# A change to a kernel

A Trainium2 kernel in Tile for eight cores. Each change is traced through the code before it is run; then its result is given, and at the end why.

## The inputs

From the reference program:

~~~python
kernel_name = 'mk_conv_attn_hybrid_d2_conv_nchw512_r2_37b21f'
~~~

The reference program's inputs, by name, type and shape, before any split over the cores:

~~~text
x: bfloat16 [16, 256, 32, 32]
L0_conv_Wq: bfloat16 [32, 256]
L0_conv_bq: bfloat16 [32]
L0_conv_Wk: bfloat16 [32, 256]
L0_conv_bk: bfloat16 [32]
L0_conv_Wv: bfloat16 [32, 256]
L0_conv_bv: bfloat16 [32]
L0_conv_Wo: bfloat16 [256, 32]
L0_conv_bo: bfloat16 [256]
L0_conv_gamma: bfloat16 [1]
L1_attn_K1_w: bfloat16 [256, 256]
L1_attn_K1_b: bfloat16 [256]
L1_attn_Q1_w: bfloat16 [256, 256]
L1_attn_K2_w: bfloat16 [256, 256]
L1_attn_K2_b: bfloat16 [256]
L1_attn_Q2_w: bfloat16 [256, 256]
L1_attn_V_w: bfloat16 [256, 256]
L1_attn_lambda_q1: bfloat16 [8, 1]
L1_attn_lambda_k1: bfloat16 [8, 1]
L1_attn_lambda_q2: bfloat16 [8, 1]
L1_attn_lambda_k2: bfloat16 [8, 1]
L1_attn_gn_w: bfloat16 [256]
L1_attn_gn_b: bfloat16 [256]
L1_attn_out_w: bfloat16 [256, 256]
L1_attn_out_b: bfloat16 [256]
L1_ffn_router: bfloat16 [256, 8]
L1_ffn_shared_gate: bfloat16 [256, 128]
L1_ffn_shared_up: bfloat16 [256, 128]
L1_ffn_shared_down: bfloat16 [128, 256]
L1_ffn_W_gate: bfloat16 [8, 256, 128]
L1_ffn_W_up: bfloat16 [8, 256, 128]
L1_ffn_W_down: bfloat16 [8, 128, 256]
~~~

## The kernel

This version passes the check below. Parts that the changes do not touch are left out, as marked.

~~~python
import concourse.bass as bass
from concourse import mybir
from concourse.kernels.custom_comms.operand import get_peer_info
from concourse.libnrt import PhysicalAddress
from concourse.replica_groups import logical_to_physical_core_id
BF = mybir.dt.bfloat16
F32 = mybir.dt.float32
I32 = mybir.dt.int32
AF = mybir.ActivationFunctionType
ALU = mybir.AluOpType
AX = mybir.AxisListType
NB = 2
C = 256
N = 1024
H = 8
E = 8
SCALE = 1.0 / (32.0 ** 0.5)
SAFE_SCORE = 60.0
def input_shard_spec():
    return {"x": (("core_a", "core_b", "hbm"), None, None, None)}
def kernel(tc, ins, outs):
    nc = tc.nc
    out = outs[0]
    V, S, G, T, D = nc.vector, nc.scalar, nc.gpsimd, nc.tensor, nc.sync
    from contextlib import ExitStack
    with ExitStack() as ctx:
        ctx.enter_context(nc.allow_low_precision(reason="bf16 activations"))
        W = ctx.enter_context(tc.tile_pool(name="w", bufs=1))
        A1 = ctx.enter_context(tc.tile_pool(name="act1", bufs=1))
        A2 = ctx.enter_context(tc.tile_pool(name="act2", bufs=2))
        P = ctx.enter_context(tc.tile_pool(name="ps", bufs=1, space=bass.MemoryType.PSUM))
        ET = mybir.EngineType
        with tc.manual_schedule(engines={ET.PE, ET.Activation, ET.DVE, ET.Pool}):
            body(tc, nc, ins, out, W, A1, A2, P, V, S, G, T, D)
def body(tc, nc, ins, out, W, A1, A2, P, V, S, G, T, D):
    cnt = [0]
    def nm(s):
        cnt[0] += 1
        return f"{s}{cnt[0]}"
    def wt(shape, dt=BF, name="w"):
        n = nm(name)
        return W.tile(shape, dt, name=n, tag=n)
    def psS():
        return P.tile([128, 1024], F32, name=nm("pS"), tag="S", bufs=3)
    fl = {"i": 0, "o": None, "hold": None}
    def psF():
        fl["i"] = fl["i"] ^ 1 if fl["o"] is None else fl["o"] ^ 1
        return P.tile([128, 512], F32, name=nm("pF"), tag=f"F{fl['i']}", bufs=1)[:]
    def psO():
        fl["o"] = (fl["i"] if fl["hold"] is None else fl["hold"]) ^ 1
        return P.tile([128, 512], F32, name=nm("pO"), tag=f"F{fl['o']}", bufs=1)
    def pieces(ps_fn, start=0, width=512):
        n = 512
        for c in range(0, width, n):
            yield ps_fn()[:, 0:n], slice(start + c, start + c + n)
# ... lines 56 to 66 left out
    def row_bcast(ap, n):
        return ap.rearrange("(o c) -> o c", o=1).to_broadcast([128, n])
# ... lines 69 to 81 left out
    def col2(name):
        t = wt([128, 2])
        D.dma_start(out=t[:], in_=ins[name].rearrange("(m p) -> p m", p=128))
        return t
    wn = {}
    def load_w(n):
        t = A2.tile([128, 2, 256], BF, name="wn" + n, tag="a", bufs=10)
        D.dma_start(out=t[:], in_=ins[f"L1_attn_{n}_w"].rearrange("(m p) c -> p m c", p=128))
        wn[n] = t
# ... lines 91 to 98 left out
    lam_in = wt([128, 4, 8])
    for i, n in enumerate(("q1", "k1", "q2", "k2")):
        D.dma_start(out=lam_in[:, i, :], in_=row_bcast(ins["L1_attn_lambda_" + n].rearrange("a b -> (a b)"), 8))
    xt1 = wt([128, 2, N], name="x")
# ... lines 103 to 116 left out
    G.memset(ident[:], 0.0)
    G.affine_select(out=ident[:], in_=ident[:], compare_op=ALU.not_equal, fill=1.0, base=0,
                    pattern=[[-1, 128]], channel_multiplier=1)
    cen = wt([128, 2, 256], name="cen")
# ... lines 121 to 140 left out
    def warm(n):
        if "t" not in wtile:
            wtile["t"] = P.tile([128, 512], F32, name=nm("pW"), tag="F1", bufs=1)
        for _ in range(n):
            T.matmul(wtile["t"][:], cen[:, 0, 0:128], cen[:].rearrange("p k c -> p (k c)"), start=True, stop=True)
    warm(13)
    pt = P.tile([128, 2048], BF, name="ptw", tag="S", bufs=3)
# ... lines 148 to 164 left out
    def prep_wo():
        pt = P.tile([128, 2048], BF, name="ptwo", tag="S", bufs=3)
        for m in range(2):
            T.transpose(pt[0:32, 128 * m:128 * m + 128], wo_n[:, m, :], ident[:])
        V.tensor_copy(woT[:], pt[0:32, 0:256].rearrange("p (m c) -> p m c", m=2))
        V.tensor_copy(wv32[:], wv_ext[:])
        V.tensor_reduce(womean[:], woTf, axis=AX.X, op=ALU.add)
        V.tensor_scalar(womean[:], womean[:], 1.0 / 256, None, ALU.mult)
        V.tensor_scalar(woTc[:], woTf, womean[:, 0:1], None, ALU.subtract)
        V.scalar_tensor_tensor(woTl[:], woTf, womean[:, 0:1], woTc[:], ALU.subtract, ALU.subtract)
# ... lines 175 to 178 left out
    def prep():
        for n in ("Q1", "K1", "V", "Q2", "K2", "out"):
            pt = psF().bitcast(BF) if n == "out" else psS()[:].bitcast(BF)
            for m in range(2):
                for k in range(2):
                    T.transpose(pt[:, 256 * k + 128 * m:256 * k + 128 * m + 128], wn[n][:, m, 128 * k:128 * k + 128], ident[:])
            t = wt([128, 2, 256], name="wT" + n)
            (V.tensor_copy if n == "out" else S.copy)(t[:], pt[:, 0:512].rearrange("p (k c) -> p k c", k=2))
            wT[n] = t
            yield
    def prep_lambda():
        l2 = wt([128, 2, 8], F32)
        lv = lam_in[:].rearrange("p (a b) h -> p a b h", b=2)
        V.tensor_tensor(l2[:], lv[:, :, 0, :], lv[:, :, 1, :], ALU.mult)
        S.activation(l2[:], l2[:], AF.Exp)
        V.tensor_tensor(neglam[:], l2[:, 1, :], l2[:, 0, :], ALU.subtract)
        V.tensor_scalar(neglam[:], neglam[:], -0.2, None, ALU.add)
    def prep_out():
        wom = wt([128, 2], F32)
        V.tensor_reduce(wom[:], wT["out"][:], axis=AX.X, op=ALU.add)
        V.tensor_scalar(wom[:], wom[:], 1.0 / 256, None, ALU.mult)
        for k in range(2):
            V.tensor_scalar(outTc[:, k, :], wT["out"][:, k, :], wom[:, k:k + 1], None, ALU.subtract)
        V.tensor_copy(outb32[:], outb[:])
        V.tensor_copy(outbc[:], center_cols(outb, psF))
        yield 0.0
    def small(shape, dt=F32, name="sm"):
        return A2.tile(shape, dt, name=nm(name), tag=name + "_" + "_".join(map(str, shape)) + str(dt), bufs=4)
    def center_cols(col, ps_fn):
        ps = ps_fn()
        for m in range(2):
            for k in range(2):
                T.matmul(ps[:, m:m + 1], cen[:, k, 128 * m:128 * m + 128], col[:, k:k + 1], start=(k == 0), stop=(k == 1))
        return ps[:, 0:2]
# ... lines 213 to 227 left out
    def tmp4(name):
        return A2.tile([128, 2, N], BF, name=nm(name), tag="tmp4", bufs=4)
    def ln_apply(tcen, dst, ps_fn, out):
        fill = ps_fn is psF
        sq = None if "sq" in out else tmp4("sq")
        def square(hf, m):
            sl = slice(512 * hf, 512 * hf + 512)
            if fill:
                G.tensor_tensor(sq[:, m, sl], tcen[:, m, sl], tcen[:, m, sl], ALU.mult)
            else:
                S.activation(sq[:, m, sl], tcen[:, m, sl], AF.Square)
        def inv_std(hs):
            n = 4 * len(hs)
            ps = ps_fn()
            for j in range(n):
                for k in range(2):
                    c = 512 * hs[0] + 128 * j
                    T.matmul(ps[:, j:j + 1], sq[:, k, c:c + 128], ones_col[:], start=(j == 0 and k == 0), stop=(j == n - 1 and k == 1), skip_group_check=True)
            r = rsqrt(ps[:, 0:n], n, 1e-5, None)
            hi = small([128, n], BF, name="rhi")
# ... lines 248 to 251 left out
        def scale(hf, hi, lo, j0):
            for pb, sl in pieces(ps_fn, 512 * hf):
                n = (sl.stop - sl.start) // 128
                for j in range(n):
                    o = pb[:, 128 * j:128 * j + 128]
                    jj = sl.start // 128 - j0 + j
                    T.matmul(o, hi[:, jj:jj + 1].to_broadcast([128, 128]), ident[:], start=True, stop=False, skip_group_check=True)
                    T.matmul(o, lo[:, jj:jj + 1].to_broadcast([128, 128]), ident[:], start=False, stop=True, skip_group_check=True)
                for m in range(2):
                    V.tensor_tensor(dst[:, m, sl], tcen[:, m, sl], pb, ALU.mult)
        if fill and "sq" not in out:
            for hf in range(2):
                for m in range(2):
                    square(hf, m)
            yield 5.4
        if fill or "sq" in out:
            if "sq" in out:
                sq = out["sq"]
# ... lines 270 to 272 left out
            for hf in range(2):
                scale(hf, hi, lo, 0)
                yield 0.4
        else:
            for m in range(2):
                square(0, m)
# ... lines 279 to 284 left out
            r, hi, lo = inv_std((1,))
            ps_fn = psF
            yield 3.0
            scale(1, hi, lo, 4)
            yield 0.4
    st = [dict() for _ in range(NB)]
    def stage_l0(b, ps_fn):
        x = x_sb[b]
        pk = ps_fn()
        for rr in range(4):
            for k in range(2):
                T.matmul(pk[:, 0:256], wkpad[:, k, rr, :], x[:, k, 256 * rr:256 * rr + 256], start=(rr == 0 and k == 0), stop=(rr == 3 and k == 1))
        kt = A2.tile([128, 8, 32], F32, name=nm("kt"), tag="kt")
        V.tensor_scalar(kt[:].rearrange("p j d -> p (j d)"), pk[:, 0:256], bk4[:, 0:1], None, ALU.add)
# ... lines 299 to 304 left out
        qt = A2.tile([128, 8, 32], F32, name=nm("qt"), tag="qt")
# ... lines 306 to 321 left out
        m1 = A2.tile([32, 257], BF, name=nm("m1"), tag="m1")
        m1l = A2.tile([32, 256], BF, name=nm("m1l"), tag="m1l")
# ... lines 324 to 331 left out
        wc = A2.tile([128, 2, 256], BF, name=nm("weffc"), tag="weffc", bufs=1)
        wcl = A2.tile([128, 2, 256], BF, name=nm("weffl"), tag="weffl", bufs=1)
        wp = A2.tile([128, 2, 256], BF, name=nm("weff"), tag="weff")
# ... lines 335 to 347 left out
        beff = A2.tile([128, 2], F32, name=nm("beff"), tag="beff")
# ... lines 349 to 355 left out
        tcn = A2.tile([128, 2, N], F32, name=nm("tcen"), tag="tcen")
        st[b].update(beff=beff, tcen=tcn)
        for hf in range(2):
            for m in range(2):
                ms = slice(128 * m, 128 * m + 128)
                for pc, sl in pieces(ps_fn, 512 * hf):
                    fl["hold"] = fl["i"]
                    for wi, w_ in enumerate((wc, wcl)):
                        for k in range(2):
                            T.matmul(pc, w_[:, k, ms], x[:, k, sl], start=(wi == 0 and k == 0), stop=(wi == 1 and k == 1))
                        if wi == 0 and ps_fn is psF:
                            yield 0.0
                    fl["hold"] = None
                    V.tensor_scalar(tcn[:, m, sl], pc, beffc[:, m:m + 1], None, ALU.add)
                    yield 0.0
        for k in range(2):
            ks = slice(128 * k, 128 * k + 128)
            pe = psF()[:, 0:256]
            T.matmul(pe, m1[:, ks], woTf, start=True, stop=False, skip_group_check=True)
            T.matmul(pe[:, ks], ident[:], ident[:], start=False, stop=True, skip_group_check=True)
# ... lines 376 to 378 left out
    def stage_proj(b, ps_fn):
        xn = tmp4("xn")
        qk = {}
        for n in ("Q1", "K1", "Q2", "K2"):
            qk[n] = A2.tile([128, 2, N], BF, name=nm(n), tag="p" + n)
        v = vone[b]
        st[b].update(qk=qk)
        ln = ln_apply(st[b]["tcen"], xn, ps_fn, {})
        order = [("K1", 0, 1), ("Q2", 0, 0), ("K2", 0, 0), ("V", 0), ("V", 1), ("V", 2), ("V", 3), ("K2", 0, 1),
                 ("Q1", 0, 1), ("Q2", 0, 1), ("Q1", 1, 0), ("K1", 1, 0), ("K1", 1, 1), ("Q2", 1, 0), ("K2", 1, 0), ("K2", 1, 1), ("Q1", 1, 1), ("Q2", 1, 1)]
        first = [("Q1", 0, 0), ("K1", 0, 0)]
        if ps_fn is psF:
            yield from ln
            order = first + order
        else:
            next(ln)
            yield
            next(ln)
            for item in first:
                one(b, item, xn, ps_fn)
            yield
            yield from ln
        for item in order:
            one(b, item, xn, psF)
            yield 0.0
    def one(b, item, xn, ps_fn):
        qk, v = st[b]["qk"], vone[b]
        n = item[0]
        if n == "V":
            for jj in range(2):
# ... lines 409 to 412 left out
                V.tensor_copy(v[:, j, :, 0:32], pp.rearrange("p (h d) -> p h d", h=H))
        else:
            _, m, hf = item
            t = qk[n]
            for pp, sl in pieces(ps_fn, 512 * hf):
                for k in range(2):
                    T.matmul(pp, wT[n][:, k, 128 * m:128 * m + 128], xn[:, k, sl], start=(k == 0), stop=(k == 1))
                if ps_fn is not psF:
                    if n[0] == "K":
                        S.activation(t[:, m, sl], pp, AF.Identity, bias=kb32[n][:, m:m + 1])
                    else:
                        S.copy(t[:, m, sl], pp)
                elif n[0] == "K":
                    V.tensor_scalar(t[:, m, sl], pp, kb[n][:, m:m + 1], None, ALU.add)
                else:
                    V.tensor_copy(t[:, m, sl], pp)
        ready.add((b,) + item)
# ... lines 430 to 436 left out
    def stage_bound():
        cols = wt([128, 8], F32, name="bndc")
        for i in range(4):
            n, m = str(i // 2 + 1), i % 2
            ms = slice(128 * m, 128 * m + 128)
            pg = psF()
            for z, w_ in enumerate((wT["Q" + n], wT["K" + n])):
                for k in range(2):
                    T.matmul(pg[:, 128 * z:128 * z + 128], w_[:, k, ms], w_[:, k, ms], start=(k == 0), stop=(k == 1))
            gq = A2.tile([128, 128], F32, name=nm("gq"), tag="gq", bufs=1)
            gk = A2.tile([128, 128], F32, name=nm("gk"), tag="gk", bufs=1)
# ... lines 448 to 450 left out
            yield 1.5
            pv = psF()
            T.matmul(pv[:, 0:1], gq[:], kb32["K" + n][:, m:m + 1], start=True, stop=True)
            V.tensor_tensor(cols[:, 4 + i:5 + i], pv[:, 0:1], kb32["K" + n][:, m:m + 1], ALU.mult)
            yield 0.5
        ph = psF()
        T.matmul(ph[:, 0:8], blk32[:], cols[:], start=True, stop=True)
        sums = wt([128, 8], F32, name="bnds")
# ... lines 459 to 469 left out
        V.memset(one[:], 1.0)
        pc = psF()
        T.matmul(pc[0:1, 0:1], ok[:], one[:], start=True, stop=True)
        V.tensor_copy(safe[:], pc[0:1, 0:1])
        yield 0.5
    def attn_by_max(b):
        qk, v = st[b]["qk"], vone[b]
        o = A2.tile([128, 8, C], BF, name=nm("o"), tag="o")
        st[b]["o"] = o
        for h in range(H):
            hg, rows = h // 4, slice(32 * (h % 4), 32 * (h % 4) + 32)
            for qt in range(8):
                outs_ = []
                for n in ("1", "2"):
# ... lines 484 to 489 left out
                    a = A2.tile([128, 1024], BF, name=nm("a"), tag="a", bufs=10)
                    S.activation(a[:], ps[:], AF.Exp, scale=SCALE, bias=m[:, 0:1])
                    pt = psF().bitcast(BF)
                    for kt in range(8):
                        T.transpose(pt[:, 128 * kt:128 * kt + 128], a[:, 128 * kt:128 * kt + 128], ident[:])
                    at = A2.tile([128, 1024], BF, name=nm("a"), tag="a", bufs=10)
                    V.tensor_copy(at[:], pt)
                    po = psF()
                    for kt in range(8):
                        T.matmul(po[:, 0:33], at[:, 128 * kt:128 * kt + 128], v[:, kt, h, :], start=(kt == 0), stop=(kt == 7))
# ... lines 500 to 510 left out
    def attn(b):
        qk, v = st[b]["qk"], vone[b]
        o = A2.tile([128, 8, C], BF, name=nm("o"), tag="o")
# ... lines 514 to 516 left out
        def scores(u):
# ... lines 518 to 520 left out
            yield (b, "K" + n, hg, kp // 2)
            qq, kk = (qk["Q1"], qk["K1"]) if s == 0 else (qk["Q2"], qk["K2"])
            ps = [psS(), psS()]
            for k2 in range(2):
# ... lines 525 to 530 left out
            for hp in range(2):
                a = A2.tile([128, 2, 2, 256], BF, name=nm("a"), tag="a", bufs=10)
# ... lines 533 to 535 left out
        def av(u):
# ... lines 537 to 543 left out
            for h in range(4):
                for k2 in range(2):
                    for qt in range(2):
                        first = kp == 0 and h == 0 and k2 == 0 and qt == 0
                        last = kp == 3 and h == 3 and k2 == 1 and qt == 1
                        T.matmul(pov[:, qt, h, :], aa[h // 2][:, h % 2, k2, 128 * qt:128 * qt + 128], v[:, 2 * kp + k2, 4 * hg + h, :],
                                 start=first, stop=last, skip_group_check=True)
# ... lines 551 to 554 left out
            if s == 0:
                live["o1"] = A2.tile([128, 2, 4, 32], F32, name=nm("o1"), tag="o1", bufs=2)
                V.tensor_tensor(live["o1"][:], pov[:, :, :, 0:32], r[:].rearrange("p a (h o) -> p a h o", o=1).to_broadcast([128, 2, 4, 32]), ALU.mult)
            else:
                V.tensor_tensor(r[:], r[:], neglam[:, 4 * hg:4 * hg + 4].rearrange("p (o h) -> p o h", o=1).to_broadcast([128, 2, 4]), ALU.mult)
                o2 = A2.tile([128, 2, 4, 32], F32, name=nm("o2"), tag="o2", bufs=2)
# ... lines 561 to 564 left out
            fl["o"], fl["i"] = None, fl["o"]
        yield from scores(0)
        n = len(units)
        for u in range(n):
            if u + 1 < n:
                yield from scores(u + 1)
            if u % 4 == 3:
                todo = [u - 3, u - 2]
            elif u % 4 == 0 and u:
                todo = [u - 2, u - 1]
            else:
                todo = []
            yield not todo
            for w in todo:
                yield from av(w)
            yield True
        yield from av(n - 2)
        yield from av(n - 1)
    def stage_gn(b, k, ps_fn):
        o = st[b]["o"]
        if k == 0:
            st[b].update(oT=A2.tile([128, 2, N], BF, name=nm("oT"), tag="oT"), wA=A2.tile([128, 2, 256], BF, name=nm("wA"), tag="wA"),
                         wAc=A2.tile([128, 2, 256], BF, name=nm("wAc"), tag="wAc"), bc=A2.tile([128, 2], BF, name=nm("bc"), tag="bc"))
        oT, wA, wAc, bc = (st[b][n] for n in ("oT", "wA", "wAc", "bc"))
        stt = small([128, 4, 6], name="bst")
        for qc in range(4):
            while landed.get((b, k, qc), 1e9) > clock[0]:
                yield "wait"
            ptv = ps_fn()[:, 0:256].bitcast(BF)
            for j in range(2):
                T.transpose(ptv[:, 128 * j:128 * j + 128], o[:, 2 * qc + j, 128 * k:128 * k + 128], ident[:])
            V.tensor_copy(oT[:, k, 256 * qc:256 * qc + 256], ptv[:, 0:256])
            V.bn_stats(stt[:, qc, :], oT[:, k, 256 * qc:256 * qc + 256])
            yield 1.0
        mv = small([128, 2], name="bmv")
        V.bn_aggr(mv[:], stt[:])
        ex = small([128, 2], name="bex")
        V.tensor_copy(ex[:, 0:1], mv[:, 0:1])
        V.scalar_tensor_tensor(ex[:, 1:2], mv[:, 0:1], mv[:, 0:1], mv[:, 1:2], ALU.mult, ALU.add)
        yield 1.0
        pg = ps_fn()
        T.matmul(pg[:, 0:2], grp[:], ex[:], start=True, stop=True)
        ge = small([128, 2], name="bge")
        V.tensor_copy(ge[:], pg[:, 0:2])
        var = small([128, 1], name="bvar")
        V.tensor_tensor(var[:], ge[:, 0:1], ge[:, 0:1], ALU.mult)
        V.tensor_tensor(var[:], ge[:, 1:2], var[:], ALU.subtract)
        rs = rsqrt(var[:], 1, 1e-5, None)
        aw = small([128, 1], name="baw")
        V.tensor_tensor(aw[:], rs, gnw[:, k:k + 1], ALU.mult)
        t = small([128, 1], name="bt")
        V.tensor_tensor(t[:], ge[:, 0:1], aw[:], ALU.mult)
        V.tensor_tensor(bc[:, k:k + 1], gnb[:, k:k + 1], t[:], ALU.subtract)
        V.tensor_scalar(wAc[:, k, :], outTc[:, k, :], aw[:, 0:1], None, ALU.mult)
        V.tensor_scalar(wA[:, k, :], wT["out"][:, k, :], aw[:, 0:1], None, ALU.mult)
        yield 4.0
    def stage_post(b, ps_fn):
# ... lines 622 to 626 left out
        biasc = A2.tile([128, 2], F32, name=nm("biasc"), tag="biasc")
# ... lines 628 to 632 left out
        bias = A2.tile([128, 2], F32, name=nm("bias"), tag="bias")
        V.tensor_tensor(bias[:], pb[:, 0:2], outb32[:], ALU.add)
        yield 1.2
        btot = A2.tile([128, 2], F32, name=nm("btot"), tag="btot")
# ... lines 637 to 639 left out
        info = {}
        tail = ps_fn is not psF
        info["sq"] = tmp4("sq")
        for hf in range(2):
            for m in range(2):
# ... lines 645 to 649 left out
                if tail:
                    S.activation(info["sq"][:, m, sl], tcn[:, m, sl], AF.Square)
                else:
                    (G if m else V).tensor_tensor(info["sq"][:, m, sl], tcn[:, m, sl], tcn[:, m, sl], ALU.mult)
                    V.tensor_copy(thi[:, m, sl], tcn[:, m, sl])
                    G.tensor_tensor(tlo[:, m, sl], tcn[:, m, sl], thi[:, m, sl], ALU.subtract)
                yield 1.8 if hf and m else 0.0
        xn2 = A2.tile([128, 2, N], BF, name=nm("xn2"), tag="xn2", bufs=1)
        ln = ln_apply(tcn, xn2, ps_fn, info)
        if tail:
# ... lines 660 to 666 left out
            warm(6)
        else:
            yield from ln
        st[b].update(btot=btot, xn2=xn2)
        def router():
# ... lines 672 to 674 left out
            for j in range(8):
                for i_, t_ in enumerate((thi, tlo)):
                    for k in range(2):
                        T.matmul(pr[:, 8 * j:8 * j + 8], t_[:, k, 128 * j:128 * j + 128], rout[:, k, :], start=(j == 0 and i_ == 0 and k == 0),
                                 stop=(j == 7 and i_ == 1 and k == 1), skip_group_check=True)
                if j == 3 and not tail:
                    fl["hold"] = fl["i"]
                    yield 0.0
# ... lines 683 to 698 left out
            cw = A2.tile([128, 8, 8], BF, name=nm("cw"), tag="cw")
            V.tensor_tensor(cw[:], ex[:], den[:].rearrange("p (j o) -> p j o", o=1).to_broadcast([128, 8, 8]), ALU.mult)
            st[b].update(cw=cw)
            yield 2.0
        if not tail:
            yield from router()
            return
        next(ln)
        next(ln)
        st[b]["router"] = router()
        yield
    def ffn_out(b, hf, hh, ps_fn):
        x, oT, wA, wp, btot = (x_sb[b],) + tuple(st[b][k] for k in ("oT", "wA", "weff", "btot"))
        yo = A2.tile([128, 2, 2, 256], BF, name=nm("yo"), tag="yo", bufs=3)
        yout[2 * b + hf] = yo
        for m in range(2):
            ms = slice(128 * m, 128 * m + 128)
            for py, sl in pieces(ps_fn, 512 * hf):
                fl["hold"] = fl["i"]
                for k in range(2):
                    T.matmul(py, wp[:, k, ms], x[:, k, sl], start=(k == 0), stop=False)
                for k in range(2):
                    T.matmul(py, wA[:, k, ms], oT[:, k, sl], start=False, stop=False)
                for e in range(9):
                    T.matmul(py, wd[:, e, ms], hh[:, :, e, :], start=False, stop=(e == 8))
                    if ps_fn is psF and e % 2 == 0 and e < 8:
                        yield 0.0
                fl["hold"] = None
                V.tensor_scalar(yo[:, :, m, :], py.rearrange("p (q c) -> p q c", q=2), btot[:, m:m + 1], None, ALU.add)
                yield 0.0
    def halves(ap):
        return ap.rearrange("p (q c) -> p q c", q=2)
    def bcast_cw(b, ps_fn):
        cw = st[b]["cw"]
        cwT = A2.tile([8, N], BF, name=nm("cwT"), tag="cwT", bufs=1)
        for hf in range(2):
            for pc, sl in pieces(ps_fn, 512 * hf):
                for c in range(sl.start, sl.stop, 128):
                    T.matmul(pc[0:8, c - sl.start:c - sl.start + 128], cw[:, c // 128, :], ident[:], start=True, stop=True)
                V.tensor_copy(cwT[:, sl], pc[0:8, :])
            D.dma_start(out=cwd[b, hf], in_=cwT[:, 512 * hf:512 * hf + 512])
            yield 1.0
    def load_cb(b, hf, whole=False):
        r = []
        for q in range(2):
            cb = A2.tile([128, 4, 512], BF, name=nm("cb"), tag="tmp4", bufs=4)
            D.dma_start(out=cb[:], in_=cwd[b, hf, 4 * q:4 * q + 4].rearrange("(o e) n -> o e n", o=1).to_broadcast([128, 4, 512]))
            r += [cb] if whole else [cb[:, e, :] for e in range(4)]
        return r
    def stage_ffn_fill(b, ps_fn, ship):
        xn2 = st[b]["xn2"]
        yield from bcast_cw(b, ps_fn)
        for hf in range(2):
            sl = slice(512 * hf, 512 * hf + 512)
            cb = load_cb(b, hf)
            hh = A2.tile([128, 2, 9, 256], BF, name=nm("hh"), tag="hh", bufs=1)
            for e in range(9):
                g = A2.tile([128, 512], BF, name=nm("g"), tag="g", bufs=3)
                for pg, cs in pieces(ps_fn, 512 * hf):
                    for k in range(2):
                        T.matmul(pg, wg[:, e, k, :], xn2[:, k, cs], start=(k == 0), stop=(k == 1))
                    V.tensor_copy(g[:, cs.start - 512 * hf:cs.stop - 512 * hf], pg)
                th = A2.tile([128, 512], F32, name=nm("th"), tag="th", bufs=2)
                S.activation(th[:], g[:], AF.Tanh, scale=0.5)
                yield 0.0
                gu = A2.tile([128, 512], BF, name=nm("gu"), tag="gu", bufs=2)
                for pu, cs in pieces(ps_fn, 512 * hf):
                    for k in range(2):
                        T.matmul(pu, wu[:, e, k, :], xn2[:, k, cs], start=(k == 0), stop=(k == 1))
                    rl = slice(cs.start - 512 * hf, cs.stop - 512 * hf)
                    V.scalar_tensor_tensor(gu[:, rl], g[:, rl], 0.5, pu, ALU.mult, ALU.mult)
                if e == 0:
                    V.scalar_tensor_tensor(hh[:, :, e, :], halves(th[:]), 1.0, halves(gu[:]), ALU.add, ALU.mult)
                else:
                    gt = A2.tile([128, 512], BF, name=nm("gt"), tag="gt", bufs=2)
                    V.scalar_tensor_tensor(gt[:], th[:], 1.0, gu[:], ALU.add, ALU.mult)
                    G.tensor_tensor(hh[:, :, e, :], halves(gt[:]), halves(cb[e - 1]), ALU.mult)
                yield 0.0
            yield from ffn_out(b, hf, hh, ps_fn)
            for qh in range(2):
                ship(2 * b + hf, qh, yout[2 * b + hf])
            yield 0.0
    def stage_ffn_tail(b, ship):
        xn2 = st[b]["xn2"]
        x, oT, wA, wp, btot = (x_sb[b],) + tuple(st[b][k] for k in ("oT", "wA", "weff", "btot"))
        cbs = {}
        hall = A2.tile([128, 2, 9, 256], BF, name=nm("hh"), tag="hh", bufs=1)
        hh = {}
        yo = [A2.tile([128, 2, 2, 256], BF, name=nm("yo"), tag="yo", bufs=3) for _ in range(2)]
        def gates_pe(q, es):
            sl = slice(256 * q, 256 * q + 256)
            hf, rl = q // 2, slice(256 * (q % 2), 256 * (q % 2) + 256)
            hh[q] = hall[:, q % 2]
            return [one_gate(q, hf, sl, e, min(2, es.stop - e)) for e in range(es.start, es.stop, 2)]
        def one_gate(q, hf, sl, e, n):
            p = psS()[:].rearrange("p (z e q) -> p z e q", z=2, e=2)
            for z, w_ in enumerate((wg, wu)):
                for i in range(n):
                    for k in range(2):
                        T.matmul(p[:, z, i, :], w_[:, e + i, k, :], xn2[:, k, sl], start=(k == 0), stop=(k == 1))
            def finish():
                g = A2.tile([128, 2, 256], BF, name=nm("g"), tag="g", bufs=3)
                S.activation(g[:, 0:n, :], p[:, 0, 0:n, :], AF.Silu)
                hv = hh[q][:, e:e + n, :]
                V.tensor_tensor(hv, g[:, 0:n, :], p[:, 1, 0:n, :], ALU.mult)
            return finish
        def gates(q, es):
            for e in range(es.start, es.stop, 2):
                gates_pe(q, range(e, min(e + 2, es.stop)))[0]()
        def weigh(q):
            hf, rl = q // 2, slice(256 * (q % 2), 256 * (q % 2) + 256)
            if q == 0:
                cw = st[b]["cw"]
                for e in range(0, 8, 2):
                    pc = psF()
                    for i in range(2):
                        for j in range(2):
                            T.matmul(pc[:, 256 * i + 128 * j:256 * i + 128 * j + 128], cw[:, j, e + i:e + i + 1].to_broadcast([128, 128]), ident[:], start=True, stop=True)
                    hv = hh[q][:, 1 + e:3 + e, :]
                    V.tensor_tensor(hv, hv, pc.rearrange("p (e c) -> p e c", e=2), ALU.mult)
                return
            for i in range(2):
                hv = hh[q][:, 1 + 4 * i:5 + 4 * i, :]
                V.tensor_tensor(hv, hv, cbs[hf][i][:, :, rl], ALU.mult)
        def outs_(q, ship):
            sl = slice(256 * q, 256 * q + 256)
            hf, rl = q // 2, slice(256 * (q % 2), 256 * (q % 2) + 256)
            for m in range(2):
                py = psF()
                ms = slice(128 * m, 128 * m + 128)
                p = py[:, 0:256]
                for k in range(2):
                    T.matmul(p, wp[:, k, ms], x[:, k, sl], start=(k == 0), stop=False)
                for k in range(2):
                    T.matmul(p, wA[:, k, ms], oT[:, k, sl], start=False, stop=False)
                for e in range(9):
                    T.matmul(p, wd[:, e, ms], hh[q][:, e, :], start=False, stop=(e == 8))
                V.tensor_scalar(yo[hf][:, q % 2, m, :], p, btot[:, m:m + 1], None, ALU.add)
                if q == 3:
                    ship(2 * b + 1, 1, yo[1], (m,))
            if q < 3:
                ship(2 * b + hf, q % 2, yo[hf])
        rt = st[b]["router"]
        gates(0, range(0, 9))
        next(rt)
        gates(1, range(0, 4))
        run(rt)
        gates(1, range(4, 6))
        for _ in bcast_cw(b, psF):
            pass
        for hf in range(2):
            cbs[hf] = load_cb(b, hf, True)
        gates(1, range(6, 9))
        weigh(0)
        outs_(0, ship)
        weigh(1)
        gates(2, range(0, 9))
        weigh(2)
        outs_(1, ship)
        gates(3, range(0, 9))
        weigh(3)
        outs_(2, ship)
        outs_(3, ship)
    yout = {}
    cwd = nc.dram_tensor("cwd", [NB, 2, 8, 512], BF)
    recvs = [nc.dram_tensor(f"recv{i}", [4, 2, 8, 128, 2, 256], BF) for i in range(2)]
    recv = recvs[0]
    outv = out.rearrange("(r b) (m p) (f h) w -> b f m p r (h w)", b=2, m=2, f=2)
    def send(cc, sem, blk, qh, yo, ms, recv):
        mm = slice(ms[0], ms[-1] + 1)
        for arm in tc.SwitchCoreId([mybir.EngineType.Pool], n=128):
            base = arm.logical - arm.logical % 8
            r = arm.logical % 8
            if r == 0:
                tot = 0
                for q in range(1, 8):
                    src = PhysicalAddress.from_phys(logical_to_physical_core_id(base + q, arm.node_id_4), node_id=arm.node_id_4)
                    tot += bin(peer_mask(src, arm.pa)).count("1")
                cc.wait_entry_barrier(synchronizes=[])
                cc.wait_inc(sem, tot, acquire=[recv[blk, qh, 1:8, :, mm]])
            else:
                dst = PhysicalAddress.from_phys(logical_to_physical_core_id(base, arm.node_id_4), node_id=arm.node_id_4)
                cc.remote_dma(recv[blk, qh, r, :, mm], yo[:, qh, mm], remote_sem=sem,
                              pid=dst.pnc, routing_id=dst.rid, dma_engine_mask=peer_mask(arm.pa, dst))
    def store(blk, qh, yo, ms, recv):
        b, hf = blk // 2, blk % 2
        cs = slice(256 * qh, 256 * qh + 256)
        for m in ms:
            D.dma_start(out=outv[b, hf, m, :, 0, cs], in_=yo[:, qh, m, :])
            D.dma_start(out=outv[b, hf, m, :, 1:8, cs], in_=recv[blk, qh, 1:8, :, m].rearrange("r p c -> p r c"))
    def chain(*gs):
        for g in gs:
            yield from g()
    def run(*gens):
        gens = list(gens)
        while gens:
            for g in list(gens):
                try:
                    next(g)
                except StopIteration:
                    gens.remove(g)
    class Fill:
        def __init__(self, *streams):
            self.gens, self.at = list(streams), [0.0] * len(streams)
            self.gap, self.last = 0.8, -9.0
            self.mid = None
        def step(self, i):
            v = next(self.gens[i], "over")
            if v == "over":
                self.at[i] = 1e12
                return False
            self.mid = i if fl["hold"] is not None else None
            self.at[i] = clock[0] + (0.9 if v == "wait" else v or 0.0)
            return v != "wait"
        def any_step(self):
            for i in range(len(self.gens)) if self.mid is None else [self.mid]:
                if self.at[i] <= clock[0] + 0.1 and self.step(i):
                    self.last = clock[0]
                    return
        def offer(self, room):
            clock[0] += 0.92
            if room and clock[0] >= self.last + self.gap:
                self.any_step()
        def need(self, key):
            while key not in ready:
                if self.mid is not None:
                    self.step(self.mid)
                    continue
                for i in reversed(range(len(self.gens))):
                    if self.step(i):
                        break
        def over(self):
            return min(self.at) >= 1e12
    def weave(main, fill, side=iter(())):
        for what in main:
            if isinstance(what, tuple):
                fill.need(what)
            else:
                fill.offer(what)
                next(side, None)
    def after(what, gen):
        while what not in ready:
            yield "wait"
        yield from gen()
    def note(key, gen):
        yield from gen()
        ready.add(key)
    l0 = stage_l0(0, psS)
    pr = prep()
    next(l0)
    next(l0)
    prep_wo()
    next(pr)
    next(pr)
    warm(1)
    next(l0)
    next(pr)
    V.tensor_scalar(gbo[:], bo_c[:], gam[:, 0:1], None, ALU.mult)
    V.tensor_scalar(gboc[:], center_cols(bo_c, psS), gam[:, 0:1], None, ALU.mult)
    warm(5)
    next(l0)
    next(pr)
    warm(3)
    next(l0)
    next(l0)
    next(pr)
    warm(4)
    next(l0)
    warm(1)
    for _ in range(3):
        next(l0)
    for n in ("K1", "K2"):
        V.tensor_copy(kb32[n][:], kb[n][:])
    proj0 = stage_proj(0, psS)
    next(proj0)
    next(l0)
    prep_lambda()
    warm(3)
    next(proj0)
    next(proj0)
    def rest0():
        for v in proj0:
            yield v
        for _ in pr:
            yield 0.0
        yield from prep_out()
        for v in l0:
            yield v
    def mark(b, g):
        yield from g
        ready.add((b, "end"))
    cms = []
    def open_cc():
        cm = tc.collective(replica_groups=[list(range(8))], shared_outs=[recvs[len(cms) // 2][:]], sems=9 if not cms else 8)
        cms.append(cm)
        cms.append(cm.__enter__())
        yield 0.0
    def ship(blk, qh, yo, ms=(0, 1)):
        cc, rcv = cms[-1], recvs[len(cms) // 2 - 1]
        send(cc, cc.sems[2 * blk + qh + (ms == (1,))], blk, qh, yo, ms, rcv)
        with tc.If(pid == 0):
            store(blk, qh, yo, ms, rcv)
    def slow_down():
        fill.gap = 1.3
        yield "wait"
    proj1 = stage_proj(1, psF)
    def proj1a():
        for v in proj1:
            yield v
            if (1, "Q2", 0, 1) in ready:
                break
        ready.add("proj1a")
    fill = Fill(chain(lambda: stage_gn(0, 0, psF), lambda: note("gn0", lambda: stage_gn(0, 1, psF)), lambda: stage_gn(1, 0, psF), lambda: stage_gn(1, 1, psF)),
                chain(rest0, slow_down, stage_bound, lambda: stage_l0(1, psF), proj1a, lambda: after((0, "end"), open_cc), lambda: after("gn0", lambda: stage_post(0, psF)),
                      lambda: stage_ffn_fill(0, psF, ship)),
                after("proj1a", lambda: proj1))
    wtile.clear()
    weave(mark(0, attn(0)), fill)
    fill.gap = 0.8
    n_safe = nc.values_load(safe[0:1, 0:1], min_val=0, max_val=128)
    weave(mark(1, attn(1)), fill)
    wtile.clear()
    while fl["hold"] is not None:
        fill.step(fill.mid)
    fl["o"] = 1
    clock[0] = 1e9
    warm(4)
    n = 0
    while not fill.over():
        for i in (1, 2, 0):
            if fill.at[i] < 1e12:
                fill.step(i)
                while fl["hold"] is not None:
                    fill.step(i)
                n += 1
                warm(2 if n < 3 else 5)
    run(stage_post(1, psS))
    wtile.clear()
    fl["o"] = None
    stage_ffn_tail(1, ship)
    cms[0].__exit__(None, None, None)
    with tc.If(n_safe < 128):
        run(open_cc())
        for b in range(NB):
            run(stage_l0(b, psF))
            run(stage_proj(b, psF))
            attn_by_max(b)
            for k in range(2):
                run(stage_gn(b, k, psF))
            run(stage_post(b, psF))
            run(stage_ffn_fill(b, psF, ship))
        cms[2].__exit__(None, None, None)
def peer_mask(src, dst):
    return get_peer_info(src, dst).peer_dma_mask
~~~

## The check

Each version is built for the chip and then run in the instruction-level simulator with its race detector on. The run must end, and the outputs must be finite and agree with the reference within bounds. A version can fail by a data race, a semaphore race, a deadlock, NaN or inf, wrong values, a read of memory that it has not written, or a refusal by the build. The simulator fills memory that was never written with NaN and refuses most reads of bytes that still belong to an earlier tile. Tile gives a tile its slot at its first write; tiles of one tag take their slots in the order in which the code first writes them, while other ready work may be reordered; a deadlock over slots is found when the kernel is built.

## Change 1, to the kernel above

~~~diff
--- before.py
+++ after.py
@@ -989,17 +989,17 @@
         ready.add((b, "end"))
     cms = []
     def open_cc():
-        cm = tc.collective(replica_groups=[list(range(8))], shared_outs=[recvs[len(cms) // 2][:]], sems=9 if not cms else 8)
+        cm = tc.collective(replica_groups=[list(range(8))], shared_outs=[r[:] for r in recvs], sems=17)
         cms.append(cm)
         cms.append(cm.__enter__())
         yield 0.0
-    def ship(blk, qh, yo, ms=(0, 1)):
-        cc, rcv = cms[-1], recvs[len(cms) // 2 - 1]
-        send(cc, cc.sems[2 * blk + qh + (ms == (1,))], blk, qh, yo, ms, rcv)
+    def ship(blk, qh, yo, ms=(0, 1), again=0):
+        cc, rcv = cms[1], recvs[again]
+        send(cc, cc.sems[9 * again + 2 * blk + qh + (ms == (1,))], blk, qh, yo, ms, rcv)
         with tc.If(pid == 0):
             store(blk, qh, yo, ms, rcv)
     def slow_down():
-        fill.gap = 1.3
+        fill.gap = 1.0
         yield "wait"
     proj1 = stage_proj(1, psF)
     def proj1a():
@@ -1009,14 +1009,14 @@
                 break
         ready.add("proj1a")
     fill = Fill(chain(lambda: stage_gn(0, 0, psF), lambda: note("gn0", lambda: stage_gn(0, 1, psF)), lambda: stage_gn(1, 0, psF), lambda: stage_gn(1, 1, psF)),
-                chain(rest0, slow_down, stage_bound, lambda: stage_l0(1, psF), proj1a, lambda: after((0, "end"), open_cc), lambda: after("gn0", lambda: stage_post(0, psF)),
+                chain(rest0, slow_down, lambda: stage_l0(1, psF), proj1a, lambda: after((0, "end"), open_cc), lambda: after("gn0", lambda: stage_post(0, psF)),
                       lambda: stage_ffn_fill(0, psF, ship)),
-                after("proj1a", lambda: proj1))
+                after("proj1a", lambda: chain(lambda: proj1, stage_bound)))
     wtile.clear()
     weave(mark(0, attn(0)), fill)
     fill.gap = 0.8
+    weave(mark(1, attn(1)), fill)
     n_safe = nc.values_load(safe[0:1, 0:1], min_val=0, max_val=128)
-    weave(mark(1, attn(1)), fill)
     wtile.clear()
     while fl["hold"] is not None:
         fill.step(fill.mid)
@@ -1036,9 +1036,7 @@
     wtile.clear()
     fl["o"] = None
     stage_ffn_tail(1, ship)
-    cms[0].__exit__(None, None, None)
     with tc.If(n_safe < 128):
-        run(open_cc())
         for b in range(NB):
             run(stage_l0(b, psF))
             run(stage_proj(b, psF))
@@ -1046,7 +1044,7 @@
             for k in range(2):
                 run(stage_gn(b, k, psF))
             run(stage_post(b, psF))
-            run(stage_ffn_fill(b, psF, ship))
-        cms[2].__exit__(None, None, None)
+            run(stage_ffn_fill(b, psF, lambda *a: ship(*a, again=1)))
+    cms[0].__exit__(None, None, None)
 def peer_mask(src, dst):
     return get_peer_info(src, dst).peer_dma_mask
~~~

### Trace

1. The hunks in order.
   - `open_cc`: one collective with `shared_outs=[r[:] for r in recvs]` and `sems=17`, in place of two with 9 and 8.
   - `ship`: gains `again=0`; uses `cms[1]`, `recvs[again]`, `cc.sems[9 * again + 2 * blk + qh + (ms == (1,))]`.
   - `slow_down`: gap 1.3 becomes 1.0.
   - `Fill`: `stage_bound` leaves stream 1 and follows `proj1` in stream 2.
   - `n_safe = nc.values_load(safe[0:1, 0:1], ...)` moves behind `weave(mark(1, attn(1)), fill)`.
   - Tail: the first `__exit__` moves behind the `If`; inside it `run(open_cc())` and `cms[2].__exit__` go, and `ship` is called with `again=1`.

2. Semaphore indices. First pass, `again=0`: blk 0..3, qh 0..1. `2 * blk + qh` gives 0..7. The tail ships q=3 as `ship(2 * b + 1, 1, yo[1], (m,))`, blk 3, qh 1: m=0 gives 7, m=1 gives 8. `ms == (1,)` is true only there. So 0..8, nine distinct semaphores. Second pass: `9 + 2 * blk + qh`, `ms=(0, 1)`, 9..16. The top index 16 fits 17, and no index repeats, so no wait can be met by another block's increments.

3. The lambda `lambda *a: ship(*a, again=1)` is called as `ship(2 * b + hf, qh, yout[2 * b + hf])`, three positionals. `ms` takes its default. It binds correctly.

4. `cms[1]` is the entered object: `cms.append(cm)` puts the manager at 0, `cms.append(cm.__enter__())` the handle at 1. `recvs` is defined before `ship` runs. `recvs[0]` and `recvs[1]` are separate DRAM tensors of the same shape, both now in `shared_outs`. Does any ship run before `open_cc`? In stream 1 `open_cc` precedes `stage_post(0)` and `stage_ffn_fill(0)`; the tail follows later. It closes.

5. The second-pass sends inside `tc.If(n_safe < 128)`. Formerly the `If` opened its own collective; now the collective spans the `If`, and its exit stands outside. On a core whose `n_safe` is 128 the branch is skipped, so semaphores 9..16 are neither raised nor awaited there. Could cores disagree? `safe` comes from `ok` and `cols`, formed from `wT["Q"..]`, `wT["K"..]` and `kb32`, in the printed lines. The input spec shards only `x`, so the weights are the same on all eight cores and the branch is taken alike. With that, core 0 waits only if peers send. Lines 459 to 469, which make `ok`, are left out.

6. Does an open collective with a conditional use break the builder? Its `wait_entry_barrier` is called in each r == 0 arm, `cc.wait_entry_barrier(synchronizes=[])`, already nine times in the first pass. In the second pass it is repeated under the `If`. In the passing code the first-pass `cc` was likewise used in nested arms, and the second inside the `If` entirely. Nothing printed shows a refusal of use in an `If` with entry outside. The Trainium skill does not say how a collective object behaves under a branch. The conditional waits have fresh semaphores, so no increments cross.

7. Could a peer's second-pass write arrive before core 0 is ready? It targets `recvs[1]`, which core 0 reads in `store` only after `cc.wait_inc(sem, tot, acquire=[recv[blk, qh, 1:8, :, mm]])`. First-pass reads touch only `recvs[0]`. No overlap. The output `outv` is written twice when the branch is taken, both from core 0's D queue by tracked DMAs.

8. Does `stage_bound` run before the load? `safe` is written by `V.tensor_copy(safe[:], pc[0:1, 0:1])` at the end of `stage_bound`. Stream 2 is now `after("proj1a", lambda: chain(lambda: proj1, stage_bound))`. The load stands after `weave(mark(1, attn(1)), fill)` but before the `while not fill.over()` drain. Is `stage_bound` finished within the two weaves? If not, the load is traced before the writer of `safe`, reading unwritten memory.

9. Count offers. `attn` yields one plain item per `scores` end and one per `av` pair: `yield not todo`, then `yield True` per u. `scores` yields tuples; lines 514 to 520 and 537 to 543 are partly hidden. The units: s over 2, hg over 2, kp over 4, and q pairs over 4 (256 queries each of 1024), so 64 per batch. Per u two offers: 128 offers per batch plus any hidden in `av`. Each advances `clock[0]` by 0.92, 118 per batch. Half the u have `todo`, so about 96 rooms per batch. With a gap of 1.0 and 0.92 per offer, steps come at most every second offer; with gap 0.8 at every room.

10. Which stream is served? `any_step` walks `range(len(self.gens))` and takes the first one due, so stream 2 goes last. Stream 2 has `yield "wait"` until `proj1a`. Then in batch 1 the `need` calls matter: `while key not in ready` steps `reversed(range(...))`, stream 2 first. The scores of batch 1 with hg = 1 need `("K1", 1, 0)`, `("K2", 1, 1)`; order ends `("Q1", 1, 1), ("Q2", 1, 1)`. A key such as `(1, "Q2", 1, 1)`, needed by the later query halves of hg = 1, forces `proj1` to its last item, in the course of attn(1). The yield after that item remains.

11. After that, `stage_bound` must be advanced by `any_step` alone, or by a needed key, and no key remains. It takes per i two yields (1.5 and 0.5), and a few at the end: around nine or ten steps. It is reached only when streams 0 and 1 are not due or, when stepped, only yield `"wait"` or end. Stream 1 has `open_cc`, `stage_post(0)`, `stage_ffn_fill(0)`: the FFN yields per half 18 times from the gates, plus 2 × 5 from the outputs plus more, about 60 in all, most `yield 0.0` and so due at each offer. Stream 0 has gn(0), waiting on `landed`, then gn(1).

12. Does stream 1 starve stream 2 for all of attn(1)? `stage_post(0)` yields 1.8, 1.2, 5.4 and similar, during which `at[1]` lies ahead of the clock and stream 2 steps. `ln_apply` with "sq" and `router` add 3.0-like gaps in hidden lines; `bcast_cw` adds 1.0 twice. Before the FFN, `proj1` itself has ten remaining items to absorb those slots, though `need` may draw some. With roughly 96 rooms in attn(1), about 60 FFN steps, 11 `stage_post` steps, about 12 `gn` steps and some 20 for `proj1` and bound come to about 103. The totals are close, and the drain loop `while not fill.over()` shows that work is expected to remain. The order of hg among the units lies in lines 514 to 516, left out, so the exact trip cannot be had.

13. What would a late bound do? The load would read `safe`, whose only printed writer is that last copy; its allocation lies in left-out lines. An unwritten tile would be refused or hold NaN bits. The drain order `(1, 2, 0)` shows streams 1 and 2 may both be alive after the weave. If stream 1 finishes its work in attn(1), the bound finishes as well.

14. PSUM flips: `stage_bound` holds no `fl["hold"]` and uses `psF` with tags F0 and F1 in alternation; each `pv` is consumed before the next allocation. Its `one` at `V.memset(one[:], 1.0)` is local. The other order does not alter that. The tags `gq`, `gk` have no other printed users.

15. Weighing. The collective merge closes on distinct semaphores and distinct DRAM tensors. The moved load is the riskiest access: `safe` is read before the drain, while its writer now sits last in the lowest-priority stream, behind an FFN stream due at nearly every offer. The printed counts put the sum of steps at or above the rooms, so an unwritten read is a real possibility, yet the tuned gap of 1.0 and the waits in streams 0 and 1 leave room for its ten steps. The forecast leans to a pass, with a read of unwritten `safe` as the main danger.

Verdict before the run: it passes the check (chance of passing: 60 in 100).

### Result

The version read memory that it had not written, or went out of bounds.

~~~text
concourse.bass_interp.WorkerFailure: Worker process crashed during simulation: 1 (exit code 1), 2 (exit code 1), 3 (exit code 1), 4 (exit code 1), 5 (exit code 1), 6 (exit code 1), 7 (exit code 1), 8 (exit code 1)
Worker 1 raised RuntimeError: Attempt to read data for sbuf tensor safe25_191 (id: 36) accessed memory that's uninitialized
(The other workers' errors are in this exception's `raised`, and on stderr.)
~~~

## Trying a fix

Steps 8 and 13 name this fault. Worker 1's uninitialized sbuf tensor `safe25_191` is the `safe` that `n_safe` loads before `while not fill.over()` has driven `stage_bound` to its last copy. The load has to follow that loop, the only point that guarantees every stream is exhausted.

~~~diff
--- before.py
+++ after.py
@@ -1017,5 +1017,4 @@
     fill.gap = 0.8
     weave(mark(1, attn(1)), fill)
-    n_safe = nc.values_load(safe[0:1, 0:1], min_val=0, max_val=128)
     wtile.clear()
     while fl["hold"] is not None:
@@ -1033,4 +1032,5 @@
                 n += 1
                 warm(2 if n < 3 else 5)
+    n_safe = nc.values_load(safe[0:1, 0:1], min_val=0, max_val=128)
     run(stage_post(1, psS))
     wtile.clear()
~~~

`fill.over()` is true only when all three streams have ended, so the copy into `safe` precedes the load in program order and Tile orders the pair. The load keeps one register value alive over the same tail as before. The remaining risk is a second fault that the first one hid: the one collective with 17 semaphores, held open across `tc.If(n_safe < 128)`, had no completed run. The printed indices and buffers stay distinct, so a pass is more likely. Chance of passing: 83 in 100.

The patched version passed the check.

The run confirms that a load behind the drain loop meets a written `safe`; whether `tc.If(n_safe < 128)` was taken is not shown, and the patched version was not run on a chip. The patch cures the fault and gives up the load's place before the drain. The register value is therefore no longer alive over the drain, so "the same tail as before" holds only from `run(stage_post(1, psS))` on. "The load has to follow that loop" is too strong: a key set after `stage_bound` and forced before the load would do. Directly before the `If`, also behind the loop, is another place.

## Why change 1 failed

A read must be emitted after its writer: a dependency on a later write cannot help an earlier read. That such a read is refused comes from the message and the check's own text. No key depends on `stage_bound`, so `need` never forces it. In the passing kernel it stood in stream 1 before `stage_l0(1)`, and got its steps during the first weave.

Without the simulator's check, whatever bytes `safe` held would choose `tc.If(n_safe < 128)`. If core 0 took the branch and a peer did not, counts that core 0 announced would stay unmet, and the end of the kernel waits for every announced count (not run).

The trace in hindsight. Step 8 asked the right question, and step 15 closed it wrongly. Step 12's own estimate was about 103 steps. The rooms number 64 from `yield True` plus 33 from `yield not todo` (31 of 64 units have work), so 97. The sum exceeded the rooms, yet a pass was forecast. Steps that `need` draws use no room, so the sum points to the failure but does not prove it.

Step 15 relied on "the tuned gap of 1.0". Offers lie 0.92 apart, so gaps of 1.0 and 1.3 alike allow a step at most every second offer and the hunk gains none; `fill.gap = 0.8` is set again before `attn(1)` in any case. The waits it cited help stream 2 mainly until the FFN begins; from there `yield 0.0` keeps stream 1 due at nearly every offer.

Step 13 said that if stream 1 finishes, "the bound finishes as well"; nothing printed ties the two. Its remark that streams 1 and 2 may both be alive after the weave was right and should have weighed more: in the failing version the drain loop stands after the load and is where leftover `stage_bound` steps run. The patched version moves the load behind that loop, so its order no longer rests on a step count.

Step 12 has smaller slips. After `("Q2", 0, 1)` eight items of `proj1` remain, not ten. The printed `yield 5.4` is skipped in `stage_post`, because `info` already holds `"sq"`. The 1.0 of `bcast_cw` leaves no gap, since `any_step` allows 0.1 and the next offer comes 0.92 later.

Step 5 said that a skipped branch leaves semaphores 9..16 neither raised nor awaited. Where one arm announces a count and the other does not, the join pads the lesser arm up to it; a skipped branch on core 0 is harmless for that reason. Step 14's alternation of F0 and F1 holds only while `fl["o"]` is None; otherwise `psF` keeps to the one other tag. Neither slip bears on this failure.

To carry over. When emission is interleaved by a step scheduler and a read or its writer moves, find what forces the writer to be emitted before the read; if only a step count does, compare the steps that can come before the writer's last step with the rooms, leave out those that a key forces, and treat a sum near or above the rooms as a likely failure.
